# A change to a kernel

A Trainium2 kernel in raw Bass. Each change is traced through the code before it is run; then its result is given, and at the end why.

## The inputs

The reference program's inputs, by name, type and shape:

~~~text
x: float32 [4, 512, 128]
cond_1024: float32 [4, 128]
ctx_1024: float32 [4, 77, 128]
L0_xcond_attn1_wq: float32 [128, 1024]
L0_xcond_attn1_wk: float32 [128, 1024]
L0_xcond_attn1_wv: float32 [128, 1024]
L0_xcond_attn1_wo: float32 [1024, 128]
L0_xcond_attn1_bo: float32 [128]
L0_xcond_attn2_wq: float32 [128, 1024]
L0_xcond_attn2_wk: float32 [128, 1024]
L0_xcond_attn2_wv: float32 [128, 1024]
L0_xcond_attn2_wo: float32 [1024, 128]
L0_xcond_attn2_bo: float32 [128]
L0_xcond_ff_w1: float32 [128, 1024]
L0_xcond_ff_b1: float32 [1024]
L0_xcond_ff_w2: float32 [512, 128]
L0_xcond_ff_b2: float32 [128]
L0_xcond_norm1_w: float32 [128, 256]
L0_xcond_norm1_b: float32 [256]
L0_xcond_norm2_w: float32 [128, 256]
L0_xcond_norm2_b: float32 [256]
L0_xcond_norm3_w: float32 [128, 256]
L0_xcond_norm3_b: float32 [256]
L0_ffn_ln_g: float32 [128]
L0_ffn_ln_b: float32 [128]
L0_ffn_Wq: float32 [128, 1024]
L0_ffn_Wk: float32 [128, 1024]
L0_ffn_Wv: float32 [128, 1024]
L0_ffn_q_scale: float32 [16, 1, 64]
L0_ffn_k_scale: float32 [16, 1, 64]
L0_ffn_Wo: float32 [1024, 128]
L0_ffn_gate_w: float32 [128, 8]
L0_ffn_gate_b: float32 [8]
L0_ffn_w1: float32 [8, 128, 512]
L0_ffn_b1: float32 [8, 512]
L0_ffn_w2: float32 [8, 512, 128]
L0_ffn_b2: float32 [8, 128]
L1_xcond_W: float32 [128, 128]
L1_xcond_kernel: float32 [256, 384]
L1_xcond_recurrent_kernel: float32 [128, 384]
L1_xcond_bias: float32 [384]
L1_ffn_gate_w: float32 [8, 128]
L1_ffn_w1: float32 [8, 128, 512]
L1_ffn_w2: float32 [8, 512, 128]
~~~

## The kernel

This version passes the check below. Parts that the changes do not touch are left out, as marked.

~~~python
import math
from contextlib import ExitStack
import concourse.bass as bass
from concourse import mybir
F32 = mybir.dt.float32
BF16 = mybir.dt.bfloat16
U32 = mybir.dt.uint32
ALU = mybir.AluOpType
ACT = mybir.ActivationFunctionType
AX = mybir.AxisListType
P = 128
B = 4
S = 512
NT = S // P
CTX = 77
CPAD = 96
NP = 8
HD = 64
E = 8
FC = 4
# ... lines 21 to 28 left out
LATE = {"masks": 2 * P, "ones_half": P, "cond_t": B, "norm_w": 6 * P, "norm_b": 6, "ctx_t": B * CPAD, "ctx_k": 3 * P,
        "bo1_rows": P, "bo2_rows": P, "ffb2_rows": P, "ln_cols": 2, "g_rows": P, "b_rows": P, "qk_gain": 2 * NP,
# ... lines 31 to 35 left out
def layer_norm(nc, ln, name, src, eps_sb, ident, rows_out=None, cols_out=None, scale=None, shift=None,
               add_to=None, gain_rows=None, bias_rows=None, per=NT):
    n_tiles = B * per
    with ExitStack() as ctx:
# ... lines 40 to 42 left out
        std, rstd = sb("std", [P, n_tiles]), sb("rstd", [P, n_tiles])
        xn = rows_out if gain_rows is None and rows_out is not None else sb("xn", [P, n_tiles, P])
# ... lines 45 to 49 left out
        def _(dve):
# ... lines 51 to 56 left out
            last.then_inc(ln["aggr"].sem, 1)
            wait(dve, "sqrt", 1)
            dve.reciprocal(rstd[:], std[:]).then_inc(ln["rstd"].sem, 1)
            wait(dve, "rstd", 1)
            for b in range(B):
                for i in range(b * per, (b + 1) * per):
                    last = dve.tensor_scalar(xn[:, i, :], src[:, i // per * NT + i % per, :], mv[:, i, 0:1], rstd[:, i:i + 1], ALU.subtract,
                                             ALU.mult)
                last.then_inc(ln["xn"].sem, 1)
            if gain_rows is not None:
                wait(dve, "xn", B)
                dve.tensor_tensor(xn[:], xn[:], gain_rows, ALU.mult).then_inc(ln["gained"].sem, 1)
                wait(dve, "gained", 1)
                dve.tensor_tensor(xn[:], xn[:], bias_rows, ALU.add).then_inc(ln["biased"].sem, 1)
                wait(dve, "biased", 1)
                dve.tensor_tensor(rows_out[:], xn[:], add_to[:], ALU.add)
        @block.scalar
        def _(act):
            wait(act, "aggr", 1)
            act.activation(std[:], mv[:, :, 1], ACT.Sqrt, bias=eps_sb).then_inc(ln["sqrt"].sem, 1)
            if cols_out is not None:
                for b in range(B):
                    wait(act, "turned", b + 1)
                    act.activation(cols_out(b), tp[b][:, 0:per * P], ACT.Identity, bias=shift(b), scale=scale(b))
        if cols_out is not None:
            @block.tensor
            def _(pe):
                for b in range(B):
                    wait(pe, "xn", b + 1)
                    for j in range(per):
                        last = pe.transpose(tp[b][:, j * P:(j + 1) * P], xn[:, b * per + j, :], ident)
                    last.then_inc(ln["turned"].sem, 1)
    for what, n in (("stats", 1), ("aggr", 1), ("sqrt", 1), ("rstd", 1), ("xn", B), ("turned", B * (cols_out is not None)),
                    ("gained", gain_rows is not None), ("biased", gain_rows is not None)):
# ... lines 91 to 97 left out
def turns(eng, turn):
    for pair in range(NP):
        turn(pair)
def attention(nc, spent, name, h_cols, y, wqkv, wo, ident, out_bias=None, masks=None, norm=None, q_scale=1.0, on_pool=None):
    causal = masks is not None
    U = 2 * NT
# ... lines 104 to 111 left out
    with ExitStack() as ctx:
# ... lines 113 to 142 left out
        def _(sp):
            def turn(pair):
# ... lines 145 to 148 left out
            turns(sp, turn)
        @block.tensor
        def _(pe):
# ... lines 152 to 213 left out
            def turn(pair):
                for b in range(B):
                    it = pair * B + b
                    first = isinstance(pair, int) and it == 0
# ... lines 218 to 220 left out
                    if first:
# ... lines 222 to 224 left out
                    if norm is not None:
                        project_v(it, b)
                        if not first:
# ... lines 228 to 230 left out
                    if norm is None:
                        project_v(it, b)
                        if not first:
# ... lines 234 to 248 left out
            turns(pe, turn)
            project_out(NP * B - 1, NP - 1)
        @block.scalar
        def _(act):
# ... lines 253 to 283 left out
            def turn(pair):
# ... lines 285 to 317 left out
            turns(act, turn)
        @block.vector
        def _(dve):
# ... lines 321 to 340 left out
            def turn(pair):
                for b in range(B):
                    it = pair * B + b
                    first = isinstance(pair, int) and it == 0
# ... lines 345 to 351 left out
                    if not first:
# ... lines 353 to 376 left out
            turns(dve, turn)
            add_out(NP * B - 1, B - 1)
def first_causal(nc, spent, name, h_cols, y, wqkv, wo, ident, masks, norm, q_scale, kc, vc):
    U = 2 * B
# ... lines 381 to 667 left out
def context_attention(nc, spent, name, h_cols, y, keys, outs, s_outs, ident, out_bias):
# ... lines 669 to 672 left out
    with ExitStack() as ctx:
# ... lines 674 to 683 left out
        s_sc, s_top, s_shift, s_exp, s_total, s_rt, s_pn, s_pt, s_pte, s_po, s_y, s_y0, s_pad = (
            sem(n) for n in ("sc", "top", "shift", "exp", "total", "rt", "pn", "pt", "pte", "po", "y", "y0", "pad"))
# ... lines 686 to 695 left out
        def _(pe):
            def scores(i):
                for half in range(2):
                    u = 2 * i + half
                    wait_positive(pe, s_shift, u - 1)
# ... lines 701 to 732 left out
        def _(act):
            act.preload_act_table_set("natural_log_exp_and_others")
            for i in range(NTT + 2):
                if i < NTT:
                    for u in (2 * i, 2 * i + 1):
                        act.wait_ge(s_shift, u + 1)
# ... lines 739 to 756 left out
        def _(dve):
# ... lines 758 to 760 left out
            def shift(u):
# ... lines 762 to 764 left out
                dve.tensor_tensor(banks(shifted[:, u % 2, :]), scored(u), by_head, ALU.subtract).then_inc(s_shift, 1)
# ... lines 766 to 778 left out
            for u in range(2 * NTT + 2):
# ... lines 780 to 783 left out
                if u < 2 * NTT:
                    shift(u)
# ... lines 786 to 856 left out
def first_experts(nc, spent, name, h_cols, acc, gates, w1, b1, w2):
    RING = 3
    with ExitStack() as ctx:
# ... lines 860 to 868 left out
        s_up, s_gelu, s_down, s_acc = sem("up"), sem("gelu"), sem("down"), sem("acc")
# ... lines 870 to 879 left out
        def _(pe):
# ... lines 881 to 886 left out
            def second_product(e):
                wait_positive(pe, s_acc, e - 1)
# ... lines 889 to 908 left out
        def _(dve):
            for e in range(E):
                dve.wait_ge(s_down, e + 1)
                wait_positive(dve, s_acc, e)
# ... lines 913 to 916 left out
                last.then_inc(s_acc, 1)
def best_experts(nc, name, h_cols, h_rows, acc, gw, ident, numbers, scratch, w1, w2):
    NTT, UNITS, RING = B * NT, E * B, 8
    with ExitStack() as ctx:
# ... lines 921 to 936 left out
        first, turned, up, down = pb("first"), pb("turned"), pb("up"), pb("down")
        sums = [pb(f"sums{b}") for b in range(B)]
        s_w, s_fetch = [sem(f"w{k}") for k in range(2)], [sem(f"fetch{k}") for k in range(RING)]
        (s_copy, s_fill, s_numbers, s_lg, s_step, s_exp, s_tiles, s_tp, s_best, s_places, s_float, s_lists, s_slots, s_turn, s_tokens, s_up, s_gelu,
         s_down, s_result, s_spread, s_sums) = (
            sem(n) for n in ("copy", "fill", "numbers", "lg", "step", "exp", "tiles", "tp", "best", "places", "float", "lists", "slots", "turn", "tokens",
# ... lines 943 to 953 left out
        def _(pool):
            pool.wait_ge(s_copy, 16)
            pool.wait_ge(s_slots, B)
            for i, e, b in units:
                wait_positive(pool, s_turn, i - RING + 1)
# ... lines 959 to 962 left out
        def _(pe):
# ... lines 964 to 966 left out
            def turn_tokens(i, e, b):
                pe.wait_ge(s_fetch[i % RING], 16 * (i // RING + 1))
                wait_positive(pe, s_tokens, i - 1)
                pe.transpose(turned[:, i % 2 * P:i % 2 * P + P], fetched[:, i % RING, :], ident).then_inc(s_turn, 1)
# ... lines 971 to 991 left out
            for i in range(NTT):
                last = pe.matmul(first[:, i * E:(i + 1) * E], h_cols[:, i * P:(i + 1) * P], gw, start=True, stop=True)
# ... lines 994 to 1025 left out
        def _(dve):
            def spread_of(x):
                return x[:].rearrange("p (t a) -> p t a", a=1).broadcast_to([P, NTT, E])
            def take_tokens(i, e, b):
                dve.wait_ge(s_turn, i + 1)
# ... lines 1031 to 1045 left out
            dve.tensor_copy(logits[:], first[:, 0:NTT * E].rearrange("p (t e) -> p t e", e=E)).then_inc(s_step, 1)
# ... lines 1047 to 1174 left out
def recurrence(nc, x_t, score_w, gate_w, h_w, x_w, mask_l, mask_r, spread, h0_t, later):
    with ExitStack() as ctx:
# ... lines 1177 to 1184 left out
        def late_sem(n):
            return ctx.enter_context(nc.semaphore(f"bg_{n}"))
# ... lines 1187 to 1193 left out
        fill = sb("fill", 2 * P, BF16)
        ps_sg, ps_own, ps_tz = pb("ps_sg"), pb("ps_own"), pb("ps_tz")
        ps_s, ps_g, ps_t, ps_z = ps_sg[:, 0:P], ps_sg[:, P:2 * P], ps_tz[:, 0:P], ps_tz[:, P:2 * P]
        (s_init, s_load, s_table, s_score, s_ownmm, s_total, s_rcmm, s_zmm, s_max, s_exp, s_pt, s_rt, s_own, s_prer, s_thr, s_prez,
         s_thz, s_u, s_cin, s_cand, s_tz, s_onez, s_tc, s_h, s_olds, s_hist) = (
            sem(n) for n in ("init", "load", "table", "score", "ownmm", "total", "rcmm", "zmm", "max", "exp", "pt", "rt", "own",
                             "prer", "thr", "prez", "thz", "u", "cin", "cand", "tz", "onez", "tc", "h", "olds", "hist"))
        h_cols, x, y, g_rows, b_rows, gain, bias, ident = (later[n] for n in (
            "h_cols", "x", "y", "g_rows", "b_rows", "gain", "bias", "ident"))
        w1, b1, w2, wqkv, wo, kc, vc, masks, qk_gain, gw, gb_rows, b2 = (later[n] for n in (
            "w1", "b1", "w2", "wqkv", "wo", "kc", "vc", "masks", "qk_gain", "gate_w", "gate_b_rows", "b2"))
        bk_in, bk_pair, bk_turn, bk_out = pb("bg_in"), [pb("bg_pair0"), pb("bg_pair1")], pb("bg_turn"), pb("bg_out")
        RING = 3
        w1_sb, w2_sb, b1_sb = tile("w1", RING, FC * P), tile("w2", RING, FC, P), tile("b1", E, FC)
        u, sq, hid = tile("u", 3, S), tile("sq", 2, S), tile("hid", 2, S)
        half_gates = tile("half_gates", B * NT * E)
        s_w = [late_sem(f"w{i}") for i in range(RING)]
        s_b1, s_up, s_bu, s_bsq, s_poly, s_arg, s_bth, s_hid, s_down, s_acc = (
            late_sem(n) for n in ("b1", "up", "u", "sq", "poly", "arg", "th", "hid", "down", "acc"))
        xn = tile("xn", B, P)
        stats, mv, var, rstd, nshift, power = (tile(n, *k) for n, k in (
            ("stats", (B, 6)), ("mv", (B, 2)), ("var", (B,)), ("rstd", (B,)), ("shift", (B,)), ("power", (B,))))
# ... lines 1216 to 1223 stand in the diff
        qk_sq, ss, rn, rows = tile("qk_sq", 4, HD), tile("ss", 4), tile("rn", 4), tile("rows", 2 * P)
        q_sb, k_own, v_own = tile("q", P), tile("k_own", P), tile("v_own", 3, P)
        probs, o_sb = tile("probs", 2, S), tile("o", P)
        amax, asum, arsum, q_gain10, inverse = tile("amax", 2), tile("asum", 2), tile("arsum", 2), tile("q_gain10", NP), tile("inverse", 1)
        s_wa = [late_sem(f"wa{i}") for i in range(2)]
        (s_pj, s_asq, s_ss, s_av, s_rn, s_rows, s_qkt, s_aq, s_asc, s_amax, s_aexp, s_art, s_apn, s_apt, s_apte, s_val, s_oe, s_awo, s_add) = (
            late_sem(n) for n in ("pj", "asq", "ss", "av", "rn", "rows", "qkt", "aq", "asc", "amax", "aexp", "art", "apn", "apt", "apte",
                                  "val", "oe", "awo", "add"))
        block = ctx.enter_context(nc.Block())
        n_init = 16
        history = x_t
        C, U = E * FC, NP * B
        PACE = {1: 2, 2: 2, 3: 3}
# ... lines 1237 to 1251 stand in the diff
            return states[:, at + 2:at + 3 * B:3]
        def own_tiles(of, g):
            return of[:].rearrange("p (b t) d -> p b t d", t=NT)[:, :, g, :]
        def source(norm):
            return own_tiles(x if norm[1] == "i" else y, norm[0])
        def turned_probs(g, m):
            return u[:, 0:2, :] if PACE[g] == 2 and m % 2 else hid[:]
        def qk_bank(g):
            return bk_out if PACE[g] == 2 else bk_turn
        def chunks_at(t, first):
            for g, at in EXPERTS.items():
                if 0 <= t - at - first < C:
                    yield g, t - at - first, (g - 1) * C + t - at - first
        def units_at(t, stage):
            for g, at in ATTENTION.items():
                n, rest = divmod(t - at - STAGES[PACE[g]][stage], PACE[g])
                if rest == 0 and 0 <= n < U:
                    yield g, n, (g - 1) * U + n
        def norms_at(t, first):
            for at, norm in enumerate(NORMS):
                if t == FIRST[norm] + first:
                    yield at, norm
        def gating_at(t, first):
            for at, g in enumerate(GATING):
                if t == GATING[g] + first:
                    yield at, g
        def experts_at(t, first):
            for g, at in EXPERTS.items():
                e, rest = divmod(t - at - first, FC)
                if rest == 0 and 0 <= e < E:
                    yield g, e, (g - 1) * E + e
# ... lines 1283 to 1301 left out
        def _(pe):
# ... lines 1303 to 1312 left out
            def up(g, n, m):
                e, f = m // FC, n % FC
                wait_positive(pe, s_bu, m)
                if n == 0:
                    pe.wait_ge(s_rows, g * U)
                    pe.wait_ge(s_av, g * U)
                    pe.wait_ge(s_cols, g)
# ... lines 1320 to 1322 left out
            def down(g, n, m, half):
                e, f = m // FC, n % FC
                pe.wait_ge(s_hid, m + 1)
                if f == 0:
                    wait_positive(pe, s_acc, (e - 1) * B)
# ... lines 1328 to 1334 left out
            def project(g, n, m):
# ... lines 1336 to 1339 left out
                wait_positive(pe, s_bu, (g - 1) * C)
# ... lines 1341 to 1343 left out
            def turn_qk(g, n, m):
                pe.wait_ge(s_rows, m + 1)
                if PACE[g] == 2:
                    wait_positive(pe, s_add, m - 3)
                else:
                    wait_positive(pe, s_apte, 2 * (m - 2) + 2)
                    wait_positive(pe, s_xt, turned)
                wait_positive(pe, s_hid, (g - 1) * C)
# ... lines 1352 to 1354 left out
            def scores(g, n, m):
# ... lines 1356 to 1359 left out
                wait_positive(pe, s_acc, (g - 1) * E * B)
# ... lines 1361 to 1370 left out
            def turn_probs(g, n, m, j):
# ... lines 1372 to 1374 left out
                wait_positive(pe, s_xt, turned)
                if PACE[g] == 3 and j == 0:
# ... lines 1377 to 1381 left out
            def values(g, n, m):
# ... lines 1383 to 1386 left out
                if PACE[g] == 2:
# ... lines 1388 to 1395 left out
            def project_out(g, n, m):
                pe.wait_ge(s_oe, m + 1)
                pe.matmul(bk_out[:, P:2 * P], o_sb[:], wo_sb[:, m // B % 2, :], start=True, stop=True).then_inc(s_awo, 1)
            def turn_rows(at, norm):
                nonlocal turned
                pe.wait_ge(s_norm, B * at + B)
                pe.wait_ge(s_apte, taken)
                pe.wait_ge(s_aq, (taken + 1) // 2)
                if norm[1] == "i":
                    pe.wait_ge(s_hid, norm[0] * C)
                    turned += 1
                for j in range(B):
                    last = pe.transpose(bk_turn[:, j * P:(j + 1) * P], xn[:, j, :], ident)
                last.then_inc(s_turn, 1)
            def gate_logits(at, g):
                pe.wait_ge(s_cols, g)
                pe.wait_ge(s_aexp, 2 * g * U)
                for j in range(B):
                    last = pe.matmul(bk_pair[1][:, j * E:(j + 1) * E], tokens[:, j, g * P:(g + 1) * P], gw, start=True, stop=True)
                last.then_inc(s_lg, 1)
            def turn_gates(at, g):
                pe.wait_ge(s_gate, at + 1)
# ... lines 1418 to 1426 stand in the diff
                busy = False
                for g, n, m in chunks_at(t, 4):
                    down(g, n, m, 1)
                    busy = True
                for g, n, m in units_at(t, "turn"):
                    turn_qk(g, n, m)
                    busy = True
                for j in range(2):
# ... lines 1435 to 1440 stand in the diff
            def before_scores(t):
                busy = False
                for g, n, m in chunks_at(t, 0):
                    up(g, n, m)
                    busy = True
                for g, n, m in chunks_at(t, 3):
                    down(g, n, m, 0)
                    busy = True
                for g, n, m in units_at(t, "project"):
                    project(g, n, m)
                    busy = True
                for g, n, m in units_at(t, "out"):
                    project_out(g, n, m)
                    busy = True
                for g, n, m in units_at(t, "scores"):
                    scores(g, n, m)
                    busy = True
                for g, n, m in units_at(t, "values"):
                    values(g, n, m)
                    busy = True
                for at, norm in norms_at(t, 4):
                    if norm[1] != "h":
                        turn_rows(at, norm)
                        busy = True
                for at, g in gating_at(t, 5):
# ... lines 1466 to 1475 stand in the diff
            for t in range(S):
                if t:
                    pe.wait_ge(s_own, t)
                wait_positive(pe, s_xt, t // P)
                for c in range(4):
                    pe.matmul(ps_own[32 * c:32 * c + B, 0:96], x_t[:, B * t:B * (t + 1)], x_w[:, c, :], start=True, stop=False,
                              tile_position=(0, 32 * c), skip_group_check=True)
                busy = t and before_scores(t - 1)
                wait_positive(pe, s_u, t)
                pe.matmul(ps_s[:, 0:CTX + 1], mask_l, mask_r[:, 0:CTX + 1], start=True, stop=False, skip_group_check=True)
                if not busy:
                    wait_positive(pe, s_prez, t)
                    for i in range(6):
                        fill_in(2 * P, ps_tz)
                pe.wait_ge(s_h, t + 1)
                for b in range(B):
                    last = pe.matmul(ps_s[32 * b:32 * b + B, 0:CTX + 1], state(t), score_w[:, b, 0:CTX + 1], start=False, stop=True,
                                     tile_position=(0, 32 * b), skip_group_check=True)
                last.then_inc(s_score, 1)
                for c in range(4):
                    last = pe.matmul(ps_own[32 * c:32 * c + B, 0:P], state(t), h_w[:, c, :], start=False, stop=True,
                                     tile_position=(0, 32 * c), skip_group_check=True)
# ... lines 1498 to 1510 left out
        def _(act):
# ... lines 1512 to 1521 left out
            def tangent(g, n, m):
                act.wait_ge(s_arg, m + 1)
                wait_positive(act, s_hid, m - 1)
                if n < 2:
                    act.wait_ge(s_add, g * U)
                act.activation((bk_turn, bk_out)[m % 2][:], sq[:, m % 2, :], ACT.Tanh).then_inc(s_bth, 1)
            def normalise(at, norm, j):
                act.wait_ge(s_rstd, 4 * at + 4)
                act.activation(xn[:, j, :], source(norm)[:, j, :], ACT.Identity, bias=nshift[:, j:j + 1],
                               scale=rstd[:, j:j + 1]).then_inc(s_norm, 1)
            def take_rows(at, norm):
                g, which = norm
                act.wait_ge(s_turn, 1 + sum(w != "h" for _, w in NORMS[:at]))
                if which == "g":
                    act.activation(tokens[:, :, g * P:(g + 1) * P], bk_turn[:].rearrange("p (b t) -> p b t", t=P), ACT.Identity,
                                   bias=bias, scale=gain).then_inc(s_cols, 1)
                else:
                    act.activation(x_t[:].rearrange("p (t b) -> p b t", b=B)[:, :, g * P:(g + 1) * P],
                                   bk_turn[:].rearrange("p (b t) -> p b t", t=P), ACT.Copy).then_inc(s_xt, 1)
            def gate_exponentials(at, g):
                act.wait_ge(s_gstep, 6 * at + 3)
                act.activation(expd[:], shifted[:], ACT.Exp).then_inc(s_gexp, 1)
            def take_gates(at, g):
# ... lines 1545 to 1551 stand in the diff
                wait_positive(act, s_ss, m)
                act.activation(qk_sq[:], bk_in[:, 0:2 * P].rearrange("p (h d) -> p h d", d=HD), ACT.Square).then_inc(s_asq, 1)
            def take_v(g, n, m):
                pair, b = divmod(n, B)
                if g == 3:
                    wait_positive(act, s_val, m - 2)
                act.activation(v_own[:, m % 3, :] if g == 3 else vc[:, pair, b, g, :], bk_in[:, 2 * P:3 * P], ACT.Copy).then_inc(s_av, 1)
            def take_qk(g, n, m):
                pair, b = divmod(n, B)
                act.wait_ge(s_qkt, m + 1)
                wait_positive(act, s_asc, 2 * m)
                act.activation(k_own[:] if g == 3 else kc[:, pair, b, g * P:(g + 1) * P], qk_bank(g)[:, P:2 * P], ACT.Copy,
                               scale=qk_gain[:, NP + pair:NP + pair + 1])
                act.activation(q_sb[:], qk_bank(g)[:, 0:P], ACT.Copy, scale=q_gain10[:, pair:pair + 1]).then_inc(s_aq, 1)
            def exponentials(g, n, m, j):
                act.wait_ge(s_amax, 2 * m + j + 1)
                wait_positive(act, s_apt, 2 * (m - 1) + j + 1)
                act.activation(probs[:, j, 0:(g + 1) * P], bk_pair[j][:, 0:(g + 1) * P], ACT.Exp, bias=amax[:, j:j + 1],
                               accum_out=asum[:, j:j + 1]).then_inc(s_aexp, 1)
            def take_turned(g, n, m, j):
                act.wait_ge(s_apt, 2 * m + j + 1)
                wait_positive(act, s_val, m - 1 if PACE[g] == 2 else m)
                if n < 2:
                    wait_positive(act, s_down, 2 * (g - 1) * C)
                act.activation(turned_probs(g, m)[:, j, 0:(g + 1) * P], bk_turn[:, 0:(g + 1) * P], ACT.Copy).then_inc(s_apte, 1)
            def take_out(g, n, m):
                act.wait_ge(s_val, m + 1)
                wait_positive(act, s_awo, m)
                act.activation(o_sb[:], bk_out[:, 0:P], ACT.Copy).then_inc(s_oe, 1)
            def after_exp(t):
                for g, n, m in chunks_at(t, 1):
                    square(g, n, m)
                for g, n, m in units_at(t, "squares"):
                    square_qk(g, n, m)
                for g, n, m in units_at(t, "turn"):
                    take_qk(g, n, m)
                for g, n, m in units_at(t, "out"):
                    take_out(g, n, m)
                for g, n, m in units_at(t, "probs0"):
                    take_turned(g, n, m, 0)
                for g, n, m in units_at(t, "exp1"):
                    if PACE[g] == 2:
                        exponentials(g, n, m, 1)
                for g, n, m in units_at(t, "probs1"):
                    if PACE[g] == 3:
                        take_turned(g, n, m, 1)
                for at, norm in norms_at(t, 3):
                    normalise(at, norm, 0)
# ... lines 1600 to 1605 stand in the diff
                for g, n, m in chunks_at(t, 0):
                    unit_input(g, n, m)
                for g, n, m in units_at(t, "squares"):
                    take_v(g, n, m)
                for g, n, m in units_at(t, "probs1"):
                    if PACE[g] == 2:
                        take_turned(g, n, m, 1)
                for g, n, m in units_at(t, "exp0"):
                    exponentials(g, n, m, 0)
                for g, n, m in units_at(t, "exp1"):
                    if PACE[g] == 3:
                        exponentials(g, n, m, 1)
                for at, norm in norms_at(t, 3):
                    normalise(at, norm, 2)
                    normalise(at, norm, 3)
# ... lines 1621 to 1628 stand in the diff
            act.wait_ge(s_b1, 16)
            act.activation(cand[:], th_r[:, 0:32], ACT.Exp).then_inc(s_table, 1)
            act.wait_ge(s_table, 1)
            for t in range(S):
                act.wait_ge(s_max, t + 1)
                act.activation(p[:, 0:CTX + 1], ps_s[:, 0:CTX + 1], ACT.Exp, bias=negmax[:, 0:1], accum_out=total[:, 0:1])\
                   .then_inc(s_exp, 1)
                after_exp(t)
                act.wait_ge(s_prer, t + 1)
                act.activation(th_r[:, 1:64:2], pre_r[:], ACT.Tanh, scale=0.5).then_inc(s_thr, 1)
                act.wait_ge(s_prez, t + 1)
                act.activation(th_z[:], pre_z[:], ACT.Tanh, scale=0.5).then_inc(s_thz, 1)
                act.wait_ge(s_cin, t + 1)
                act.activation(cand[:], c_in[:, 1:64:2], ACT.Tanh).then_inc(s_cand, 1)
                act.wait_ge(s_tz, t + 1)
                act.activation(factors[:, 2:3 * B:3], th_z_t[:, 0:B], ACT.Copy, bias=0.5, scale=-0.5).then_inc(s_onez, 1)
                after_candidate(t)
        @block.gpsimd
        def _(pool):
            def argument(g, n, m):
                pool.wait_ge(s_bsq, m + 1)
                pool.tensor_scalar(sq[:, m % 2, :], sq[:, m % 2, :], GELU_CUBE, GELU_LINEAR, ALU.mult, ALU.add).then_inc(s_poly, 1)
                pool.wait_ge(s_poly, m + 1)
                pool.tensor_tensor(sq[:, m % 2, :], sq[:, m % 2, :], u[:, m % 3, :], ALU.mult).then_inc(s_arg, 1)
            def norm_scales(at, norm):
                pool.wait_ge(s_aggr, B * at + B)
                wait_positive(pool, s_norm, B * at)
                pool.tensor_scalar(var[:], mv[:, :, 1], EPS, None, ALU.add).then_inc(s_rstd, 1)
                pool.wait_ge(s_rstd, 4 * at + 1)
                pool.tensor_tensor(rstd[:], var[:], power[:], ALU.pow).then_inc(s_rstd, 1)
                pool.wait_ge(s_rstd, 4 * at + 2)
# ... lines 1660 to 1673 stand in the diff
                wait_positive(pool, s_rows, m)
                pool.tensor_scalar(ss[:], ss[:], EPS_L2, None, ALU.add).then_inc(s_rn, 1)
                pool.wait_ge(s_rn, 2 * m + 1)
                pool.tensor_tensor(rn[:], ss[:], power[:], ALU.pow).then_inc(s_rn, 1)
            def scale_probs(g, n, m, j):
                pool.wait_ge(s_aexp, 2 * m + j + 1)
                pool.tensor_tensor(arsum[:, j:j + 1], asum[:, j:j + 1], inverse[:, 0:1], ALU.pow).then_inc(s_art, 1)
                pool.wait_ge(s_art, 2 * m + j + 1)
# ... lines 1682 to 1687 stand in the diff
                    for g, n, m in units_at(t, f"scale{j}"):
                        scale_probs(g, n, m, j)
                for g, n, m in units_at(t, "scales"):
# ... lines 1691 to 1703 stand in the diff
                pool.tensor_tensor(terms[:, 0:3 * B].rearrange("p (b k) -> p b k", k=3)[:, :, 1:3],
                                   state(t).rearrange("p (b a) -> p b a", a=1).broadcast_to([P, B, 2]),
                                   signs[:].rearrange("p (b k) -> p b k", k=2), ALU.mult).then_inc(s_olds, 1)
                if t:
                    pool.tensor_copy(history[:, (t - 1) * B:t * B], state(t)).then_inc(s_hist, 1)
                after_history(t)
            pool.wait_ge(s_h, S + 1)
            pool.tensor_copy(history[:, (S - 1) * B:S * B], state(S)).then_inc(s_hist, 1)
        @block.vector
        def _(dve):
            def hidden(g, n, m):
                dve.wait_ge(s_bth, m + 1)
                wait_positive(dve, s_down, 2 * (m - 1))
                dve.scalar_tensor_tensor(out=hid[:, m % 2, :], in0=(bk_turn, bk_out)[m % 2][:], scalar=1.0, in1=u[:, m % 3, :],
                                         op0=ALU.add, op1=ALU.mult).then_inc(s_hid, 1)
            def add_expert(g, e, m, j):
                dve.wait_ge(s_down, 2 * FC * (m + 1))
                if e:
                    dve.wait_ge(s_acc, (m - 1) * B + j + 1)
                else:
                    dve.wait_ge(s_y, g)
                    dve.wait_ge(s_gstep, 6 * g)
                at = j * NT + g
                dve.scalar_tensor_tensor(out=y[:, at, :], in0=bk_pair[m % 2][:, j * P:(j + 1) * P],
                                         scalar=half_gates[:, at * E + e:at * E + e + 1], in1=y[:, at, :],
                                         op0=ALU.mult, op1=ALU.add).then_inc(s_acc, 1)
            def statistics(at, norm, j):
                g, which = norm
# ... lines 1732 to 1738 stand in the diff
            def moments(at, norm, j):
                dve.wait_ge(s_stat, B * at + j + 1)
                wait_positive(dve, s_rstd, 4 * at)
                dve.bn_aggr(mv[:, j, :], stats[:, j, :]).then_inc(s_aggr, 1)
            def spread_rows(of):
                return of[:].rearrange("p (t a) -> p t a", a=1).broadcast_to([P, B, E])
            def gate_bias(at, g):
                dve.wait_ge(s_lg, at + 1)
                dve.tensor_tensor(logits[:], bk_pair[1][:, 0:B * E].rearrange("p (t e) -> p t e", e=E),
                                  gb_rows.rearrange("p (a e) -> p a e", a=1).broadcast_to([P, B, E]), ALU.add).then_inc(s_gstep, 1)
            def gate_maximum(at, g):
                dve.wait_ge(s_gstep, 6 * at + 1)
                dve.tensor_reduce(top[:], logits[:], axis=AX.X, op=ALU.max).then_inc(s_gstep, 1)
            def gate_shift(at, g):
                dve.wait_ge(s_gstep, 6 * at + 2)
                dve.tensor_tensor(shifted[:], logits[:], spread_rows(top), ALU.subtract).then_inc(s_gstep, 1)
            def gate_sums(at, g):
                dve.wait_ge(s_gexp, at + 1)
                dve.tensor_reduce(gsum[:], expd[:], axis=AX.X, op=ALU.add).then_inc(s_gstep, 1)
            def gate_reciprocals(at, g):
                dve.wait_ge(s_gstep, 6 * at + 4)
                dve.reciprocal(rgsum[:], gsum[:]).then_inc(s_gstep, 1)
            def gate_product(at, g):
                dve.wait_ge(s_gstep, 6 * at + 5)
                dve.tensor_tensor(gate[:], expd[:], spread_rows(rgsum), ALU.mult).then_inc(s_gate, 1)
            def gate_halves(at, g):
# ... lines 1765 to 1768 left out
                dve.wait_ge(s_asq, m + 1)
                wait_positive(dve, s_rn, 2 * m)
                dve.tensor_reduce(ss[:], qk_sq[:], axis=AX.X, op=ALU.add).then_inc(s_ss, 1)
            def scale_rows(g, n, m):
                dve.wait_ge(s_rn, 2 * m + 2)
                dve.wait_ge(s_av, m + 1)
                wait_positive(dve, s_qkt, m)
                dve.tensor_tensor(rows[:].rearrange("p (h d) -> p h d", d=HD), bk_in[:, 0:2 * P].rearrange("p (h d) -> p h d", d=HD),
                                  rn[:].rearrange("p (h a) -> p h a", a=1).broadcast_to([P, 4, HD]), ALU.mult).then_inc(s_rows, 1)
            def maximum(g, n, m, j):
                dve.wait_ge(s_asc, 2 * m + j + 1)
                wait_positive(dve, s_aexp, 2 * (m - 1) + j + 1)
                dve.tensor_reduce(amax[:, j:j + 1], bk_pair[j][:, 0:(g + 1) * P], axis=AX.X, op=ALU.max, negate=True).then_inc(s_amax, 1)
            def add_out(g, n, m):
                pair, b = divmod(n, B)
                dve.wait_ge(s_awo, m + 1)
                at = b * NT + g
                if pair == 0:
                    dve.tensor_copy(y[:, at, :], bk_out[:, P:2 * P]).then_inc(s_add, 1)
                else:
                    dve.wait_ge(s_add, m - B + 1)
                    dve.tensor_tensor(y[:, at, :], y[:, at, :], bk_out[:, P:2 * P], ALU.add).then_inc(s_add, 1)
# ... lines 1791 to 1797 stand in the diff
                    add_out(g, n, m)
                for g, n, m in units_at(t, "max0"):
                    if PACE[g] == 3:
                        maximum(g, n, m, 0)
                for g, n, m in units_at(t, "max1"):
                    if PACE[g] == 2:
                        maximum(g, n, m, 1)
                for at, norm in norms_at(t, 0):
                    statistics(at, norm, 0)
                    statistics(at, norm, 1)
# ... lines 1808 to 1819 stand in the diff
                    if PACE[g] == 2:
                        maximum(g, n, m, 0)
                for g, n, m in units_at(t, "max1"):
                    if PACE[g] == 3:
                        maximum(g, n, m, 1)
                for at, norm in norms_at(t, 0):
                    statistics(at, norm, 2)
                    statistics(at, norm, 3)
# ... lines 1828 to 1834 stand in the diff
            dve.memset(power[:], -0.5).then_inc(s_init, 1)
            dve.memset(inverse[:], -1.0).then_inc(s_init, 1)
            dve.tensor_scalar(q_gain10[:], qk_gain[:, 0:NP], QK_SCALE, None, ALU.mult).then_inc(s_init, 1)
            dve.memset(total[:], 1.0).then_inc(s_init, 1)
            dve.memset(th_r[:], 0.0).then_inc(s_init, 1)
            dve.memset(terms[:], 0.0).then_inc(s_init, 1)
            dve.memset(factors[:, 0:3 * B:3], 0.0)
            dve.memset(factors[:, 1:3 * B:3], 1.0).then_inc(s_init, 1)
            dve.memset(signs[:, 0:2 * B:2], -1.0)
            dve.memset(signs[:, 1:2 * B:2], 1.0).then_inc(s_init, 1)
            dve.memset(fill[:], 1.0).then_inc(s_init, 1)
            dve.memset(ps_own[:], 0.0).then_inc(s_init, 1)
            dve.memset(ps_sg[:], 0.0).then_inc(s_init, 1)
            dve.memset(ps_z, 0.0)
            dve.memset(ps_t, 1.0).then_inc(s_init, 1)
            dve.memset(own[:], 0.0).then_inc(s_init, 1)
            halved = h_w[:, :, 32:64]
            dve.tensor_scalar(h_w[:, :, 96:P], h_w[:, :, 96:P], 0.5, None, ALU.mult).then_inc(s_init, 1)
            dve.tensor_scalar(halved, halved, 0.5, None, ALU.mult).then_inc(s_init, 1)
            dve.wait_ge(s_init, n_init)
            dve.wait_ge(s_load, 16)
            dve.tensor_copy(state(0), h0[:]).then_inc(s_h, 1)
# ... lines 1857 to 1926 left out
def program(nc, a, out):
    with ExitStack() as ctx:
        def sb(n, shape, dt=F32):
            return ctx.enter_context(nc.sbuf_tensor(n, shape, dt))
        ln = {n: Counted(ctx.enter_context(nc.semaphore(f"ln_{n}")))
              for n in ("stats", "aggr", "sqrt", "rstd", "xn", "turned", "gained", "biased")}
# ... lines 1933 to 1974 left out
        b_rows = c["b_rows"].rearrange("p (a d) -> p a d", a=1).broadcast_to([P, B * NT, P])
# ... lines 1976 to 1980 left out
        gain, bias = (lambda b: c["ln_cols"][:, 0:1]), (lambda b: c["ln_cols"][:, 1:2])
# ... lines 1982 to 1993 left out
        scale, shift = columns_of(0)
        layer_norm(nc, ln, "ln_b", y, eps, ident, cols_out=by_batch, scale=scale, shift=shift)
# ... lines 1996 to 2004 left out
        scale, shift = columns_of(1)
        layer_norm(nc, ln, "ln_c", y, eps, ident, cols_out=by_batch, scale=scale, shift=shift)
        context_attention(nc, spent, "cross", h_cols, y, cross_keys, cross_outs, s_outs, ident, c["bo2_rows"])
        cross.close()
        scale, shift = columns_of(2)
        layer_norm(nc, ln, "ln_d", y, eps, ident, cols_out=by_batch, scale=scale, shift=shift)
# ... lines 2011 to 2015 left out
        layer_norm(nc, ln, "ln_f", y, eps, ident, cols_out=by_batch, scale=gain, shift=bias)
        with ExitStack() as own:
# ... lines 2018 to 2022 left out
            layer_norm(nc, ln, "ln_g", y, eps, ident, scale=gain, shift=bias, per=HEAD, cols_out=lambda b: h_cols[:, b * S:b * S + HEAD * P])
# ... lines 2024 to 2027 left out
            layer_norm(nc, ln, "ln_h", y, eps, ident, rows_out=first_tiles(x), add_to=first_tiles(x), gain_rows=g_rows[:, 0:B, :],
                       bias_rows=b_rows[:, 0:B, :], per=1)
# ... lines 2030 to 2033 left out
            layer_norm(nc, ln, "ln_i", x, eps, ident, scale=one, shift=zero, per=1,
# ... lines 2035 to 2039 left out
            later = {"h_cols": h_cols[:], "x": x, "y": y, "g_rows": g_rows[:, 0:B, :],
                     "b_rows": b_rows[:, 0:B, :], "gain": c["ln_cols"][:, 0:1], "bias": c["ln_cols"][:, 1:2], "ident": ident,
# ... lines 2042 to 2046 left out
        layer_norm(nc, ln, "ln_j", x, eps, ident, rows_out=y, cols_out=by_batch, scale=one, shift=zero)
# ... lines 2048 to 2053 left out
def laid_out(np, i):
# ... lines 2055 to 2078 left out
    a["b_rows"] = np.broadcast_to(f["L0_ffn_ln_b"], (P, P))
# ... lines 2080 to 2124 left out
~~~

## The check

Each version is built for the chip and then run in the instruction-level simulator with its race detector on. The run must end, and the outputs must be finite and agree with the reference within bounds. A version can fail by a data race, a semaphore race, a deadlock, NaN or inf, wrong values, a read of memory that it has not written, or a refusal by the build. The simulator fills memory that was never written with NaN and refuses most reads of bytes that still belong to an earlier tile.

## Change 1, to the kernel above

~~~diff
--- before.py
+++ after.py
@@ -1216,8 +1216,8 @@
         logits, shifted, expd, gate = (tile(n, B, E) for n in ("logits", "shifted", "expd", "gate"))
         top, gsum, rgsum = (tile(n, B) for n in ("top", "gsum", "rgsum"))
         gates_t = ctx.enter_context(nc.sbuf_tensor("bg_gates_t", [E, B * P], F32))
-        s_stat, s_aggr, s_rstd, s_norm, s_gain, s_x, s_turn, s_cols, s_xt = (
-            late_sem(n) for n in ("stat", "aggr", "rstd", "norm", "gain", "x", "turn", "cols", "xt"))
+        s_stat, s_aggr, s_rstd, s_norm, s_gain, s_shift, s_x, s_turn, s_cols, s_xt = (
+            late_sem(n) for n in ("stat", "aggr", "rstd", "norm", "gain", "shift", "x", "turn", "cols", "xt"))
         s_lg, s_gstep, s_gexp, s_gate, s_gt, s_gte, s_b2, s_y = (
             late_sem(n) for n in ("lg", "gstep", "gexp", "gate", "gt", "gte", "b2", "y"))
         wa_sb, wo_sb = tile("wa", 2, 3, P), tile("wo", 2, P)
@@ -1237,15 +1237,15 @@
         ATTENTION, GATING, EXPERTS = {1: 0}, {}, {}
         for g in (1, 2, 3):
             if g > 1:
-                ATTENTION[g] = EXPERTS[g - 1] + C + (5 if PACE[g] == 2 else 2)
+                ATTENTION[g] = EXPERTS[g - 1] + C + (3 if PACE[g] == 2 else 1)
             GATING[g] = ATTENTION[g] + PACE[g] * (U - 1) + 10
-            EXPERTS[g] = GATING[g] + 5
+            EXPERTS[g] = GATING[g] + 7
         STAGES = {2: {"project": 0, "squares": 1, "scales": 1, "rows": 2, "turn": 2, "scores": 3, "max0": 4, "exp0": 4, "max1": 5, "exp1": 5,
                       "scale0": 5, "scale1": 6, "probs0": 6, "probs1": 7, "values": 8, "out": 9, "add": 10},
                   3: {"project": 0, "squares": 1, "scales": 2, "rows": 3, "turn": 3, "scores": 4, "max0": 5, "exp0": 5, "max1": 6, "exp1": 6,
                       "scale0": 6, "scale1": 7, "probs0": 7, "probs1": 8, "values": 8, "out": 9, "add": 10}}
         NORMS = [(g, n) for g in (1, 2, 3) for n in "ghi"]
-        FIRST = {n: {"g": GATING[n[0]], "h": EXPERTS[n[0]] + C + 7, "i": EXPERTS[n[0]] + C + 13}[n[1]] for n in NORMS}
+        FIRST = {n: {"g": GATING[n[0]], "h": EXPERTS[n[0]] + C + 5, "i": EXPERTS[n[0]] + C + 11}[n[1]] for n in NORMS}
         tokens = h_cols.rearrange("p (b s) -> p b s", s=S)
         def state(t):
             at = t % 2 * 3 * B
@@ -1418,9 +1418,9 @@
                 for j in range(B):
                     last = pe.transpose(bk_pair[1][0:E, j * P:(j + 1) * P], gate[:, j, :], ident)
                 last.then_inc(s_gt, 1)
-            def gate_biases(at, g):
+            def gate_biases(at, g, pair):
                 pe.wait_ge(s_gte, at + 1)
-                for j in range(B):
+                for j in (2 * pair, 2 * pair + 1):
                     last = pe.matmul(bk_pair[1][:, j * P:(j + 1) * P], gates_t[:, j * P:(j + 1) * P], b2, start=True, stop=True)
                 last.then_inc(s_b2, 1)
             def after_own(t):
@@ -1435,6 +1435,12 @@
                     for g, n, m in units_at(t, f"probs{j}"):
                         turn_probs(g, n, m, j)
                         busy = True
+                for at, g in gating_at(t, 9):
+                    turn_gates(at, g)
+                    busy = True
+                for at, g in gating_at(t, 10):
+                    gate_biases(at, g, 1)
+                    busy = True
                 if not busy:
                     wait_positive(pe, s_prez, t)
                     fill_in(2 * P, ps_tz)
@@ -1466,10 +1472,7 @@
                     gate_logits(at, g)
                     busy = True
                 for at, g in gating_at(t, 9):
-                    turn_gates(at, g)
-                    busy = True
-                for at, g in gating_at(t, 10):
-                    gate_biases(at, g)
+                    gate_biases(at, g, 0)
                     busy = True
                 return busy
             pe.wait_ge(s_init, n_init)
@@ -1545,7 +1548,7 @@
                 act.wait_ge(s_gt, at + 1)
                 act.activation(gates_t[:], bk_pair[1][0:E, :], ACT.Copy).then_inc(s_gte, 1)
             def take_biases(at, g):
-                act.wait_ge(s_b2, at + 1)
+                act.wait_ge(s_b2, 2 * at + 2)
                 act.activation(own_tiles(y, g), bk_pair[1][:].rearrange("p (b d) -> p b d", d=P), ACT.Copy).then_inc(s_y, 1)
             def square_qk(g, n, m):
                 act.wait_ge(s_pj, m + 1)
@@ -1600,6 +1603,8 @@
                     normalise(at, norm, 1)
                 for at, g in gating_at(t, 7):
                     gate_exponentials(at, g)
+                for at, g in gating_at(t, 9):
+                    take_gates(at, g)
             def after_candidate(t):
                 for g, n, m in chunks_at(t, 2):
                     tangent(g, n, m)
@@ -1621,8 +1626,6 @@
                 for at, norm in norms_at(t, 4):
                     if norm[1] != "h":
                         take_rows(at, norm)
-                for at, g in gating_at(t, 9):
-                    take_gates(at, g)
                 for at, g in gating_at(t, 10):
                     take_biases(at, g)
             act.wait_ge(s_init, n_init)
@@ -1660,14 +1663,14 @@
                 pool.tensor_tensor(nshift[:], mv[:, :, 0], rstd[:], ALU.mult).then_inc(s_rstd, 1)
                 pool.wait_ge(s_rstd, 4 * at + 3)
                 pool.tensor_scalar(nshift[:], nshift[:], -1.0, None, ALU.mult).then_inc(s_rstd, 1)
+            def shift_rows(at, g):
+                pool.tensor_tensor(own_tiles(x, g), own_tiles(x, g), b_rows, ALU.add).then_inc(s_shift, 1)
             def gain_rows(at, norm):
                 pool.wait_ge(s_norm, B * at + B)
                 pool.tensor_tensor(xn[:], xn[:], g_rows, ALU.mult).then_inc(s_gain, 1)
-            def shift_rows(at, norm):
-                pool.wait_ge(s_gain, 2 * norm[0] - 1)
-                pool.tensor_tensor(xn[:], xn[:], b_rows, ALU.add).then_inc(s_gain, 1)
             def add_rows(at, norm):
-                pool.wait_ge(s_gain, 2 * norm[0])
+                pool.wait_ge(s_gain, norm[0])
+                pool.wait_ge(s_shift, norm[0])
                 pool.tensor_tensor(own_tiles(x, norm[0]), own_tiles(x, norm[0]), xn[:], ALU.add).then_inc(s_x, 1)
             def qk_norms(g, n, m):
                 pool.wait_ge(s_ss, m + 1)
@@ -1682,6 +1685,14 @@
                 row = probs[:, j, 0:(g + 1) * P]
                 pool.tensor_scalar(row, row, arsum[:, j:j + 1], None, ALU.mult).then_inc(s_apn, 1)
             def after_history(t):
+                for at, norm in norms_at(t, 4):
+                    if norm[1] == "h":
+                        gain_rows(at, norm)
+                for at, norm in norms_at(t, 5):
+                    if norm[1] == "h":
+                        add_rows(at, norm)
+                for at, g in gating_at(t, 5):
+                    shift_rows(at, g)
                 for g, n, m in chunks_at(t, 2):
                     argument(g, n, m)
                 for j in range(2):
@@ -1691,13 +1702,6 @@
                     qk_norms(g, n, m)
                 for at, norm in norms_at(t, 2):
                     norm_scales(at, norm)
-                for at, norm in norms_at(t, 4):
-                    if norm[1] == "h":
-                        gain_rows(at, norm)
-                        shift_rows(at, norm)
-                for at, norm in norms_at(t, 5):
-                    if norm[1] == "h":
-                        add_rows(at, norm)
             pool.wait_ge(s_init, n_init)
             for t in range(S):
                 pool.wait_ge(s_h, t + 1)
@@ -1732,7 +1736,7 @@
                 if which == "g":
                     dve.wait_ge(s_add, g * U)
                 elif which == "h":
-                    dve.wait_ge(s_acc, g * E * B)
+                    dve.wait_ge(s_acc, g * E * B - B + j + 1)
                 else:
                     dve.wait_ge(s_x, g)
                 dve.bn_stats(stats[:, j, :], source(norm)[:, j, :]).then_inc(s_stat, 1)
@@ -1791,7 +1795,12 @@
             def before_maximum(t):
                 for j in range(B):
                     for g, e, m in experts_at(t, 8 + j):
-                        add_expert(g, e, m, j)
+                        if e < E - 1:
+                            add_expert(g, e, m, j)
+                for j in range(2):
+                    for g, e, m in experts_at(t, 8 + j):
+                        if e == E - 1:
+                            add_expert(g, e, m, 2 * j)
                 for g, n, m in units_at(t, "rows"):
                     scale_rows(g, n, m)
                 for g, n, m in units_at(t, "add"):
@@ -1808,12 +1817,16 @@
                 for at, norm in norms_at(t, 1):
                     moments(at, norm, 0)
                     moments(at, norm, 1)
-                for first, do in ((6, gate_bias), (7, gate_shift), (8, gate_sums), (9, gate_product)):
+                for first, do in ((6, gate_bias), (7, gate_shift), (8, gate_reciprocals), (9, gate_halves)):
                     for at, g in gating_at(t, first):
                         do(at, g)
             def before_gates(t):
                 for g, n, m in chunks_at(t, 3):
                     hidden(g, n, m)
+                for j in range(2):
+                    for g, e, m in experts_at(t, 8 + j):
+                        if e == E - 1:
+                            add_expert(g, e, m, 2 * j + 1)
                 for g, n, m in units_at(t, "squares"):
                     sum_squares(g, n, m)
                 for g, n, m in units_at(t, "max0"):
@@ -1828,7 +1841,7 @@
                 for at, norm in norms_at(t, 1):
                     moments(at, norm, 2)
                     moments(at, norm, 3)
-                for first, do in ((6, gate_maximum), (8, gate_reciprocals), (9, gate_halves)):
+                for first, do in ((6, gate_maximum), (7, gate_sums), (8, gate_product)):
                     for at, g in gating_at(t, first):
                         do(at, g)
             dve.memset(p[:], 0.0).then_inc(s_init, 1)
~~~

### Trace

1. Hunks in order.
 - Semaphores: `s_shift` is added.
 - Constants: the offset of `ATTENTION[g]` goes 5/2 to 3/1, `EXPERTS[g]` goes from `GATING[g] + 5` to `+ 7`, and `FIRST` for h/i goes +7/+13 to +5/+11.
 - PE: `gate_biases` is split into pairs with two `s_b2` increments. `turn_gates` and pair 1 move into `after_own`, and pair 0 stays in `before_scores`. All use `bk_pair[1]`.
 - ACT: `take_biases` waits for `2 * at + 2`, and `take_gates` moves to `after_exp`.
 - Pool: `shift_rows` now adds `b_rows` to `x` at gating step 5. `gain_rows` and `add_rows` move to the front, and `s_gain` counts one per group.
 - DVE: the h statistics wait for `g * E * B - B + j + 1`. The adds of the last expert take two steps, and the gate steps are packed into 6 to 9.

2. Timetable by hand, with `C` = 8·4 = 32, `U` = 8·4 = 32 and paces 2, 2, 3.
 - After, g=1: ATTENTION 0, GATING 0+62+10 = 72, EXPERTS 79, h at 116, i at 122.
 - After, g=2: ATTENTION 79+32+3 = 114, GATING 186, EXPERTS 193, h at 230, i at 236.
 - After, g=3: ATTENTION 193+32+1 = 226, GATING 226+93+10 = 329, EXPERTS 336, h at 373, i at 336+32+11 = 379.
 - Before, the same sums give ATTENTION[3] = 191+32+2 = 225, GATING[3] = 328, EXPERTS[3] = 333 and i at 333+32+13 = 378.
 The last norm therefore slips by one step, while those of groups 1 and 2 (122 and 236) stay put.

3. Gate chain: are the counts in order? DVE traces bias (6), maximum (6), shift (7), sums (7), reciprocals (8), product (8), halves (9). `gate_maximum` waits for 6at+1, `gate_shift` for 6at+2, and `gate_reciprocals` for 6at+4. ACT's `gate_exponentials` waits for 6at+3, met by the shift in `before_maximum` of step 7. `gate_sums` then waits for `s_gexp`. The chain is forward only, so this closes on those waits. The body of `gate_halves` is left out.

4. Gate PSUM bank: `turn_gates` waits for `s_gate` at+1, given at step 8. `take_gates` waits for `s_gt` and increments `s_gte`. `gate_biases(at, g, 0)` waits for `s_gte` and writes columns 0 to 255, and pair 1 writes 256 to 511. Each matmul is start and stop at once, so clearing the bank's written bits does no harm: the Trainium skill on PSUM says that `first_mm` clears bits, not data. `take_biases` needs `2 * at + 2`: 2, 4, 6 for the three groups, which is exactly both pairs. No ACT read overlaps a PE write here.

5. Adds of the last expert, g=1: at t=115, `before_maximum` does j=0 and `before_gates` does j=1; at t=116 they do j=2 and j=3. The last `down` halves fall at 113 and 114, giving `s_down` 64 = 2·4·8. Statistics at 116 wait for 29 and 30 (j=0, 1) in `before_maximum`, both given at 115. In `before_gates`, 31 and 32 come after the j=3 add in program order. The order of j in `s_acc` stays 0, 1, 2, 3, so each threshold names its own add. Scores of the next attention wait for `s_acc` 32, or 64 at t=230, which DVE reaches without needing PE iteration 231.

6. Pool: can `shift_rows` race with `add_rows` on `x`? It increments `s_shift` once per group, and `add_rows` waits for `s_shift` ≥ g and `s_gain` ≥ g, with one `gain_rows` per group. The i statistics wait for `s_x`. The sum x + b + xn matches the former one apart from rounding. The shapes [P, B, P] agree, and both operands are in SBUF. The operation carries no wait for the load of `x`; the printed former `add_rows` named no load semaphore either, and the load lines are left out. No printed line contradicts the order.

7. Does the shifted pace-3 attention disturb `bk_turn` at t=240, when the i rows of group 2 are turned? Offset 14 puts `turn_probs` j=1 of n=2 at `after_own(240)` and the `turn_qk` of n=3 at 238. `turn_rows` waits for `s_apte` ≥ `taken`. The lines that set `taken` are left out, so nothing is concluded beyond that wait.

8. Does the slip of i for g=3 meet a deadline? The consumer is in the PE loop: `wait_positive(pe, s_xt, t // P)`, followed further down in the same iteration by `busy = t and before_scores(t - 1)`. `s_xt` is incremented only by `take_rows` of an i norm, once each for g = 1, 2, 3.
 - g=1: `norms_at(t, 4)` holds at 126. `before_scores(126)` is issued in PE iteration 127, and the wait for 1 comes in iteration 128. This is in time.
 - g=2: step 240 is issued in iteration 241, and the wait for 2 comes in iteration 256. This is in time.
 - g=3 before: step 382 is issued in iteration 383, and the wait for 3 comes in iteration 384. It was in time by one iteration.
 - g=3 after: 379+4 = 383. `before_scores(383)` is issued in PE iteration 384, after `wait_positive(pe, s_xt, 384 // 128 = 3)`.

9. Following the cycle: in iteration 384 PE stands at `s_xt` ≥ 3 with `s_xt` = 2. The third increment is ACT's `take_rows` in `after_candidate(383)`, which waits for `s_turn` ≥ 1 + (non-h norms before it) = 1+5 = 6. The sixth `s_turn` increment is the `turn_rows` call that stands behind PE's blocked wait in the same queue. The printed `after_own` hunks do not call `turn_rows`; its printed call is in `before_scores`. A PE semaphore wait is not bypassed by later transposes, since matmuls run in program order. ACT stops in step 383, PE in step 384, and the other engines starve.

10. Weighing: the gate chain, bank use, adds and pool sums close on printed waits. The cycle in step 9 holds on every schedule because it follows from static issue order and counts: 383 where at most 382 is allowed. No race was found earlier. The forecast is that the run stops near step 384 with PE and ACT waiting on each other.

Verdict before the run: it deadlocks (chance of passing: 4 in 100).

### Result

The version deadlocked.

~~~text
DeadlockException: Deadlock detected!
simulate(): machine quiescent with 49 timeline(s) still parked — deadlock:
  core 0 I-35801: parked on SemWait { wait: SyncWait { sync_type: semaphore, id: 168, ant_name: Some("bg_xt"), wait_mode: sem_ge_imm, wait_value: Some(3), wait_reg: None }, receive_overhead_ns: 29 }
  core 0 I-50404: parked on SemWait { wait: SyncWait { sync_type: semaphore, id: 166, ant_name: Some("bg_turn"), wait_mode: sem_ge_imm, wait_value: Some(6), wait_reg: None }, receive_overhead_ns: 8 }
[cut]
~~~

## Trying a fix

Steps 8 and 9 found it: `bg_xt` 3 is PE's wait at iteration 384, and `bg_turn` 6 is ACT's `take_rows`; the rest is cut. Step 383 must become at most 382. Shortening the lengthened `EXPERTS` gap keeps the norm's alignment with attention.

~~~diff
--- before.py
+++ after.py
@@ -1240,5 +1240,5 @@
                 ATTENTION[g] = EXPERTS[g - 1] + C + (3 if PACE[g] == 2 else 1)
             GATING[g] = ATTENTION[g] + PACE[g] * (U - 1) + 10
-            EXPERTS[g] = GATING[g] + 7
+            EXPERTS[g] = GATING[g] + 6
         STAGES = {2: {"project": 0, "squares": 1, "scales": 1, "rows": 2, "turn": 2, "scores": 3, "max0": 4, "exp0": 4, "max1": 5, "exp1": 5,
                       "scale0": 5, "scale1": 6, "probs0": 6, "probs1": 7, "values": 8, "out": 9, "add": 10},
~~~

With 6, `EXPERTS` becomes 78, 191, 333, and the i rows turn at 125, 238 and 380, inside 126, 254 and 382. Experts start one step nearer the gates: `down` first writes `bk_pair[1]` at gating step 13, after `take_biases` at 10, and the first add comes at 14. Offsets from experts to attention and norms stay put, so `s_acc` keeps its order. Left-out waits are the remaining risk, a small one. Chance of passing: 88 in 100.

The patched version passed the check.

The pass confirms in the simulator that the cycle is gone with the last norm at 376; the version was not run on a chip. The patch cures the order of issue and adds no wait. It gives up one of the two steps that the change put between gating and experts, in all three groups. That `down` writes `bk_pair[1]` there is likely: its body is left out, and the bank is inferred from `add_expert`.

## Why change 1 failed

The rule comes from the code: an increment that a wait needs must not depend on an instruction behind that wait in the same queue. Before the change the last "i" norm started at 333 + 32 + 13 = 378, so its transpose was issued in iteration 383, one ahead of the wait. The Trainium skill's page on hangs lists unsatisfiable semaphore waits as a cause. A chip would hang too (not run).

The trace in hindsight. The forecast was right, and steps 8 and 9 decided it. Step 3 left the body of `gate_halves` open, step 6 the load of `x`, and step 7 the lines that set `taken`. The deadlock itself settles the values of none of these. The patched version keeps all three pieces of code, so its pass speaks for them in the simulator only.

To carry over. When offsets in a static software pipeline are retuned, recompute every group's step and check that no increment that a fixed wait needs depends on an instruction behind that wait in the same queue. Groups 1 and 2 kept their old norm steps here, and only the third crossed its deadline, by one iteration.
